# A change to a kernel

A Trainium2 kernel in raw Bass. Each change is traced through the code before it is run; then its result is given, and at the end why.

## The inputs

From the reference program:

~~~python
kernel_name = 'mk_conv_preact_d4_conv_nhwc128_r2_9071e2'
~~~

The reference program's inputs, by name, type and shape:

~~~text
x: float32 [16, 48, 48, 64]
L0_conv_Wf: float32 [64, 132]
L0_conv_bf: float32 [132]
L0_conv_k0: float32 [3, 3, 1, 64]
L0_conv_k1: float32 [5, 5, 1, 64]
L0_conv_k2: float32 [7, 7, 1, 64]
L0_conv_Wh: float32 [64, 64]
L0_conv_bh: float32 [64]
L0_conv_gamma: float32 [64]
L0_conv_beta: float32 [64]
L0_conv_Wp: float32 [64, 64]
L0_conv_bp: float32 [64]
L1_conv_ln_w: float32 [64]
L1_conv_ln_b: float32 [64]
L1_conv_w1: float32 [512, 64]
L1_conv_w2: float32 [64, 256]
L2_conv_A_kernel: float32 [64, 7, 7]
L2_conv_B_kernel: float32 [64, 7, 7]
L2_conv_gate_A_kernel: float32 [64, 7, 7]
L2_conv_gate_B_kernel: float32 [64, 7, 7]
L2_conv_W_out: float32 [64, 64]
L2_conv_b_out: float32 [64]
L3_conv_kernel: float32 [3, 3, 64, 64]
L3_conv_bias: float32 [64]
L3_conv_offset_w: float32 [3, 3, 64, 18]
L3_conv_offset_b: float32 [18]
~~~

## The kernel

This version passes the check below. Parts that the changes do not touch are left out, as marked.

~~~python
import concourse.bass as bass
from concourse import mybir
from collections import namedtuple
from contextlib import ExitStack
FP32 = mybir.dt.float32
BF16 = mybir.dt.bfloat16
I32 = mybir.dt.int32
U32 = mybir.dt.uint32
ALU = mybir.AluOpType
ACT = mybir.ActivationFunctionType
AX = mybir.AxisListType
B, H, W, C = 16, 48, 48, 64
HW = H * W
PITCH = W + 4
PP = PITCH + W
NR = H // 2
J = HW // 128
NG = C // 2
GN_N = 2.0 * HW
FP8_MAX = 448.0
ORG = 50
KS0 = (3, 5, 7)
RD0 = (1, 1, 2)
ND0 = tuple(4 * r + 2 for r in RD0)
BASE0 = (0, ND0[0], ND0[0] + ND0[1])
TL0 = sum(ND0) * PITCH
ZL0 = ORG + (sum(ND0) + 1) * PITCH + 50
ND2 = 10
TL2 = 3 * ND2 * PITCH
ZL2 = ORG + (3 * ND2 + 1) * PITCH + 50
TAB = (H + 1) * (W + 1)
# ... lines 32 to 40 stand in the diff
        self.eng.wait_ge(self.sem, self.base + self.n)
def halves(ap):
    return ap[0:W], ap[PITCH:PP]
def bc(ap, shape, axis):
    return ap.unsqueeze(axis).to_broadcast(shape)
def sems(nc, ctx, names):
    handles = [nc.alloc_semaphore(name=n) for n in names.split()]
    def give_back():
        nc.clear_and_free_semaphores(handles)
        nc.all_engine_barrier()
    ctx.callback(give_back)
    return namedtuple("Semaphores", names)(*handles)
class Tensors:
    def __init__(self, nc, ctx, ins, out):
        def sb(name, shape, dt=FP32):
            return ctx.enter_context(nc.sbuf_tensor(name, shape, dt))
        self.ins, self.out = ins, out
        self.zl0 = nc.dram_tensor("zl0", (C, ZL0), FP32).ap()
        self.zl2 = nc.dram_tensor("zl2", (C, 3, ZL2), FP32).ap()
# ... lines 60 to 64 left out
        self.ident = sb("ident", [128, 128])
# ... lines 66 to 69 left out
        self.mhalf = sb("mhalf", [128, 32])
        self.wf = sb("wf", [C + 1, 2 * C + 4])
        self.wh0 = sb("wh0", [C + 2, C])
        self.wh = sb("wh", [C + 2, 2, C])
        self.wp = sb("wp", [C + 1, C])
# ... lines 75 to 86 left out
        self.gt = sb("gt", [C, B])
def apv(t, offset, dims):
    return bass.AP(t.tensor, t.offset + offset, dims)
def phase_prep(nc, T):
    I = T.ins
    with ExitStack() as ctx:
        def sb(name, shape, dt=FP32):
            return ctx.enter_context(nc.sbuf_tensor(name, shape, dt))
        S = sems(nc, ctx, "p_load p_taps p_const p_dve p_pe p_zero p_pad p_toep")
# ... lines 96 to 151 left out
        def _(sp):
            for dst, src in taps:
                with nc.allow_non_contiguous_dma(reason="few weights"):
                    sp.dma_start(dst, src).then_inc(S.p_taps, 16)
            sp.wait_ge(S.p_const, 1)
            for dst, src in loads:
                with nc.allow_non_contiguous_dma(reason="few weights"):
                    sp.dma_start(dst, src).then_inc(S.p_load, 16)
            sp.wait_ge(S.p_const, 1)
            for i in range(7):
                h = (i - 3) % H
                slot, par = ((h - (H - 4)) // 2) % (H // 2), h % 2
                for j in range(7):
                    p = par * PITCH + W - 1 - (j - 3) % W
                    src = I["L2_conv_A_kernel"][:, i, j:j + 1].rearrange("c j -> j c")
                    with nc.allow_non_contiguous_dma(reason="few weights"):
                        sp.dma_start(T.apatch[p:p + 1, :, slot], src).then_inc(S.p_load, 16)
# ... lines 169 to 185 left out
        def _(pool):
# ... lines 187 to 198 left out
            nc.gpsimd.affine_select(out=T.ident[:, :], in_=T.ident[:, :], compare_op=ALU.not_equal, fill=1.0,
                                    base=0, pattern=[[-1, 128]], channel_multiplier=1).then_inc(S.p_const, 1)
            nc.gpsimd.affine_select(out=T.mirror[:, :], in_=T.mirror[:, :], compare_op=ALU.not_equal, fill=1.0,
                                    base=1 - W, pattern=[[1, PP]], channel_multiplier=1).then_inc(S.p_const, 1)
            pool.wait_ge(S.p_const, 4)
            nc.gpsimd.affine_select(out=T.mirror[:, :], in_=T.mirror[:, :], compare_op=ALU.not_equal, fill=1.0,
                                    base=-(2 * PITCH + W - 1), pattern=[[1, PP]], channel_multiplier=1)
            nc.gpsimd.affine_select(out=T.onesp[:, :], in_=T.onesp[:, :], compare_op=ALU.is_ge, fill=0.0,
                                    base=W - 1, pattern=[[0, PP]], channel_multiplier=-1)
            nc.gpsimd.affine_select(out=side[:, :], in_=side[:, :], compare_op=ALU.is_ge, fill=0.0,
                                    base=-PITCH, pattern=[[0, PP]], channel_multiplier=1).then_inc(S.p_const, 1)
# ... lines 210 to 212 left out
        def _(dve):
# ... lines 214 to 224 left out
            for l, k in enumerate(KS0):
# ... lines 226 to 228 left out
                dst = apv(z0[:, :], ORG + r0 * PITCH - flip * pad, [[p0, C], [-PITCH, k], [flip, k]])
                v.tensor_copy(dst, kt[l][:, :, :])
            for s in range(3):
                tap = k2[:, s, :].rearrange("p (i j) -> p i j", j=7)
                r0 = s * ND2 + 5 - 3
                for ver, (j0, n, sh) in enumerate(((0, 0, 0), (0, 3, W), (4, 3, -W))):
                    dst = apv(z2[:, :, :], ver * ZL2 + ORG + r0 * PITCH + 3, [[p2, C], [PITCH, 7], [-1, 7]])
                    v.tensor_copy(dst, tap)
                    if n:
                        dst = apv(z2[:, :, :], ver * ZL2 + ORG + r0 * PITCH + 3 - j0 - sh, [[p2, C], [PITCH, 7], [-1, n]])
# ... lines 239 to 298 left out
class GroupNorm:
    def __init__(self, nc, ctx, T, np_, tiles, tag, sq=None):
        def sb(name, shape):
            return ctx.enter_context(nc.sbuf_tensor(tag + name, shape, FP32))
        self.nc, self.T, self.np_, self.tiles = nc, T, np_, tiles
        self.sq = sb("sq", [np_, tiles, C])[:, :, :] if sq is None else sq
# ... lines 305 to 307 left out
        self.rs = sb("rs", [np_, NG])
# ... lines 309 to 311 left out
        self.squared, self.reduced, self.summed, self.var, self.rstd = \
            [ctx.enter_context(nc.semaphore(tag + n)) for n in ("squared", "reduced", "summed", "var", "rstd")]
# ... lines 314 to 323 left out
    def dve_stats(self, dve, link, xs, n):
        self.dve_sums(dve, xs, n)
        self.dve_var(dve, link, n)
        self.dve_scale(dve, link, n)
    def dve_sums(self, dve, xs, n):
        v = self.nc.vector
        v.tensor_reduce(self.red[:, 0:C], xs.rearrange("p j c -> p c j"), AX.X, ALU.add)
        dve.wait_ge(self.squared, n + 1)
        v.tensor_reduce(self.red[:, C:2 * C], self.sq.rearrange("p j c -> p c j"), AX.X, ALU.add).then_inc(self.reduced, 1)
    def dve_var(self, dve, link, n):
        v = self.nc.vector
        dve.wait_ge(self.summed, n + 1)
        link(v.tensor_reduce(self.ms[:, :], self.ps[:, :].rearrange("p (g t) -> p g t", t=2), AX.X, ALU.add))
        mean, sqm = self.ms[:, 0:NG], self.ms[:, NG:C]
        link(v.tensor_tensor(self.m2[:, :], mean, mean, ALU.mult))
        link(v.scalar_tensor_tensor(self.m2[:, :], self.m2[:, :], -1.0, sqm, ALU.mult, ALU.add))
        v.tensor_scalar(self.m2[:, :], self.m2[:, :], 0.0, 1e-5, ALU.max, ALU.add).then_inc(self.var, 1)
    def dve_scale(self, dve, link, n):
        v = self.nc.vector
        mean = self.ms[:, 0:NG]
        dve.wait_ge(self.rstd, n + 1)
        g2 = [self.np_, NG, 2]
        v.tensor_copy(self.a[:, :].rearrange("p (g t) -> p g t", t=2), bc(self.rs[:, :], g2, 2))
        link(v.scalar_tensor_tensor(self.d[:, :].rearrange("p (g t) -> p g t", t=2), bc(mean, g2, 2), -1.0,
                                    bc(self.rs[:, :], g2, 2), ALU.mult, ALU.mult))
    def rows(self, ap):
        return bc(ap[:, :], [self.np_, self.tiles, C], 1)
def pair_dma(nc, eng, tile, dram, n, sem, load):
    for h, part in enumerate(halves(tile)):
        side = dram[bass.ds(n, 1), h, :, :, :].rearrange("a w r c -> (a w) r c")
        with nc.allow_non_contiguous_dma(reason="256-byte rows"):
            eng.dma_start(part, side).then_inc(sem, 16) if load else eng.dma_start(side, part).then_inc(sem, 16)
def phase_a(nc, T):
    xd = T.ins["x"].rearrange("b (r h) w c -> b h w r c", h=2)
    qd = T.q.rearrange("b (r h w) c -> b h w r c", h=2, w=W)
    with ExitStack() as ctx:
        def sb(name, shape, dt=FP32):
            return ctx.enter_context(nc.sbuf_tensor("a_" + name, shape, dt))
        QG, CG = 8, 6
        S = sems(nc, ctx, "a_x_in0 a_x_in1 a_x_used a_ones a_xn a_dve a_xt_full a_xt_free a_q_full a_c_full a_q_free a_c_free a_q_ready a_q_out0 a_q_out1")
        x_in, q_out = (S.a_x_in0, S.a_x_in1), (S.a_q_out0, S.a_q_out1)
        gn = GroupNorm(nc, ctx, T, PP, NR, "a_gn_")
        xs = sb("xs", [PP, 2, NR, C])
        xn = sb("xn", [PP, 2, NR, C + 1])
        xt = sb("xt", [C + 1, NR, PP])
        xm = sb("xm", [C + 1, NR, PP])
        qs = sb("qs", [PP, 2, NR, C])
        pst = [ctx.enter_context(nc.psum_tensor(f"a_pst{k}", [C + 1, 4, PP], FP32)) for k in range(2)]
# ... lines 372 to 375 left out
        def _(sp):
            def load(n, u):
                sp.wait_ge(S.a_x_used, n + 1)
                pair_dma(nc, sp, xs[:, u, :, :], xd, n, x_in[u], True)
            def store(n, u):
                sp.wait_ge(S.a_q_ready, n + 1)
                pair_dma(nc, sp, qs[:, u, :, :], qd, n, q_out[u], False)
# ... lines 383 to 401 left out
        def _(act):
# ... lines 403 to 410 left out
            def products(n, i, u):
                for g in range(NR // 4):
                    act.wait_ge(S.a_xt_full, n * (NR // 4) + g + 1)
                    nc.scalar.activation(xt[:, 4 * g:4 * g + 4, :], pst[g % 2][:, :, :], ACT.Copy)
                    for h in (0, PITCH):
                        dst = apv(xm[:, :, :], 4 * g * PP + h + W - 1, [list(xm[:, :, :].ap[0]), [PP, 4], [-1, W]])
# ... lines 417 to 434 left out
        def _(dve):
# ... lines 436 to 448 left out
            def copies(n):
                for g in range(NR // CG):
                    dve.wait_ge(S.a_c_full, n * (NR // CG) + g + 1)
                    dst = T.R[:, :, bass.ds(n * NR + CG * g, CG)].rearrange("p c r -> p r c")
# ... lines 453 to 493 left out
        last = nc.tensor.matmul(ps, lhs_of(off), rhs_of(off), start=(k == 0), stop=(off == reach))
# ... lines 495 to 497 left out
def phase_b(nc, T):
# ... lines 499 to 501 left out
    with ExitStack() as ctx:
        def sb(name, shape, dt=FP32):
            return ctx.enter_context(nc.sbuf_tensor("b_" + name, shape, dt))
        S = sems(nc, ctx, "b_zero b_in0 b_c0 b_c1 b_c2 b_g0 b_g1 b_g2 b_acc b_dve b_t_free b_mean b_ctx b_mir "
# ... lines 506 to 515 left out
        psm = ctx.enter_context(nc.psum_tensor("b_psm", [PP, B, NR], FP32))
# ... lines 517 to 528 left out
        def _(sp):
            def load(c, k):
                sp.wait_ge(S.b_t_free, c + 1)
                for hi in range(2):
                    src = bass.AP(T.zl0.tensor, T.zl0.offset + ORG + PITCH * (1 - hi) - (W - 1) + c * ZL0, [[1, W], [1, TL0]])
                    sp.dma_start(halves(tt[k])[hi][:, :], src).then_inc(t_in[k], 16)
# ... lines 535 to 539 left out
        def _(pool):
# ... lines 541 to 544 left out
            with pool.Fori(0, C // 2) as i:
                for k in range(2):
                    c = 2 * i + k
                    pool.wait_ge(S.b_c0, c + 1)
                    src = T.R[:, bass.ds(c, 1), :].rearrange("p a (b r) -> p (a b) r", b=B)
                    nc.gpsimd.tensor_copy(b0[k][:, :, mid], src).then_inc(S.b_in0, 1)
        @block.tensor
        def _(pe):
# ... lines 553 to 557 left out
            def body(c, k, on):
                for l in range(3):
# ... lines 560 to 569 left out
                    src = ((b0[kk % 2], b1[kk], b2[kk])[l])
                    last = conv_mms(nc, ps[l][kk % 2][:, :, :], lambda off: lhs(kk, l, off),
                                    lambda off: src[:, :, HALO + off:HALO + off + NR], RD0[l])
                    last.then_inc((S.b_c0, S.b_c1, S.b_c2)[l], 1)
                    if l == 2:
                        pe.wait_ge(S.b_acc, NS + ch)
                        nc.tensor.matmul(psm[:, :, :], T.mirror[:, :], b2[kk][:, :, mid], start=True, stop=True).then_inc(S.b_mir, 1)
# ... lines 577 to 581 left out
            with pe.Fori(1, C // NS) as i:
# ... lines 583 to 592 left out
        def _(act):
            act.wait_ge(S.b_zero, 2 + 3 * NS)
            def body(c, k, on):
                for l in range(3):
# ... lines 597 to 601 left out
                    dst = ((b1[kk], b2[kk])[l][:, :, mid] if l < 2 else b3[kk % 2][:, :, :])
                    nc.scalar.activation(dst, ps[l][kk % 2][:, :, :], ACT.Gelu).then_inc((S.b_g0, S.b_g1, S.b_g2)[l], 1)
            steps(act, body)
            act.wait_ge(S.b_ctx, 1)
            nc.scalar.activation(T.gt[:, :], psg[:, :], ACT.Gelu, scale=2.0)
        @block.vector
        def _(dve):
            link = Link(dve, S.b_dve, 4)
            dve.sem_inc(S.b_acc, NS)
            def one(c, k):
                link.image(c)
                rc = T.R[:, bass.ds(c, 1), :].rearrange("p a (b r) -> p (a b) r", b=B)
                gate = [T.R[:, C + l, :].rearrange("p (b r) -> p b r", b=B) for l in range(3)]
                dve.wait_ge(S.b_g2, c + 1)
                nc.vector.tensor_reduce(csum[:, bass.ds(c, 1), :].rearrange("p a b -> p (a b)"), b3[k % 2][:, :, :], AX.X, ALU.add).then_inc(S.b_mean, 1)
                link(nc.vector.tensor_tensor(rc, b1[k][:, :, mid], gate[0], ALU.mult))
                dve.wait_ge(S.b_mir, c + 1)
                link(nc.vector.tensor_tensor(tmp[:, :, :], psm[:, :, :], gate[1], ALU.mult))
                link(nc.vector.tensor_tensor(rc, rc, tmp[:, :, :], ALU.add))
                link(nc.vector.tensor_tensor(tmp[:, :, :], b3[k % 2][:, :, :], gate[2], ALU.mult))
                nc.vector.tensor_tensor(rc, rc, tmp[:, :, :], ALU.add).then_inc(S.b_acc, 1)
            with dve.Fori(0, C // NS) as i:
                for k in range(NS):
                    one(NS * i + k, k)
def phase_c(nc, T):
    lay = "b (r h w) c -> b h w r c"
    xd = T.ins["x"].rearrange("b (r h) w c -> b h w r c", h=2)
    qd = T.q.rearrange(lay, h=2, w=W)
    od = T.x1.rearrange(lay, h=2, w=W)
# ... lines 631 to 650 stand in the diff
        block = ctx.enter_context(nc.Block())
# ... lines 652 to 675 stand in the diff
                sp.wait_ge(cout[u], 32 * B // 2)
        @block.gpsimd
        def _(pool):
            nc.gpsimd.memset(xs[:, :, :, :], 0.0)
# ... lines 680 to 780 stand in the diff
        def sb(name, shape, dt=FP32):
            return ctx.enter_context(nc.sbuf_tensor("l_" + name, shape, dt))
        S = sems(nc, ctx, "l_in0 l_in1 l_dve l_xn l_sqh l_var l_rstd l_hq l_ht_full l_tr_free l_tr_full l_ab_full l_relu l_fs l_gs l_g "
                          "l_gq l_o_full l_o_free l_x2 l_out0 l_out1 l_v l_e l_gl")
        lin, lout = (S.l_in0, S.l_in1), (S.l_out0, S.l_out1)
        gn = GroupNorm(nc, ctx, T, 128, J, "l_gn_")
        F = 4 * C
        xs = sb("xs", [128, 2, J, C])
        xn = sb("xn", [128, J, C])
        ex = sb("ex", [128, J, C])
        hq = sb("hq", [128, J, 2, C], BF16)
        ht = sb("ht", [128, J, 128], BF16)
        ra = sb("ra", [128, 3, F])
# ... lines 794 to 796 left out
        gt = sb("gt", [128, J, 2, 128], BF16)
        ot = sb("ot", [128, J, C])
        s1 = sb("s1", [128, J])
        s2 = sb("s2", [128, J])
        rs = sb("rs", [128, J])
# ... lines 802 to 811 left out
        def _(sp):
            def load(n, u):
                with nc.allow_non_contiguous_dma(reason="256-byte rows"):
                    sp.dma_start(xs[:, u, :, :], sd[bass.ds(n, 1), :, :, :].rearrange("a p j c -> (a p) j c")).then_inc(lin[u], 16)
            def store(n, u):
                sp.wait_ge(S.l_x2, n + 1)
                with nc.allow_non_contiguous_dma(reason="256-byte rows"):
                    sp.dma_start(od[bass.ds(n, 1), :, :, :].rearrange("a p j c -> (a p) j c"), xs[:, u, :, :]).then_inc(lout[u], 16)
            load(0, 0)
            load(1, 1)
            with sp.Fori(1, B // 2) as i:
                for u in range(2):
                    store(2 * i - 2 + u, u)
                    sp.wait_ge(lout[u], 16 * i)
                    load(2 * i + u, u)
            store(B - 2, 0)
            store(B - 1, 1)
# ... lines 829 to 831 left out
        def _(pool):
            with pool.Fori(0, B) as n:
                gn.pool_rstd(pool, n)
                pool.wait_ge(S.l_var, n + 1)
                nc.gpsimd.tensor_tensor(rs[:, :], s2[:, :], T.mhalf[:, 0:J], ALU.pow).then_inc(S.l_rstd, 1)
        @block.tensor
        def _(pe):
# ... lines 839 to 845 left out
            def image(n, u, ahead):
# ... lines 847 to 854 left out
                if ahead:
                    gn.pe_sum(pe, n + 1)
# ... lines 857 to 862 left out
                for k in range(J // 6):
                    pe.wait_ge(S.l_tr_free, n * NT + J // 6 + 2 * k + 4)
                    pe.wait_ge(S.l_o_free, n * (J // 6) + k + 1)
                    for t in range(6):
                        for m in range(6):
                            last = nc.tensor.matmul(pso[(u * (J // 6) + k) % 2][:, t, :], gt[:, 6 * k + t, m % 2, :], T.w2q[:, m // 2, m % 2, :],
# ... lines 869 to 880 left out
        def _(act):
            act.sem_inc(S.l_tr_free, 2)
            def square_h(n):
                act.wait_ge(S.l_xn, n + 1)
                nc.scalar.activation(ex[:, :, :], xn[:, :, :], ACT.Square).then_inc(S.l_sqh, 1)
            def h_out(n, u):
                for k in range(J // 6):
                    act.wait_ge(S.l_tr_full, n * NT + k + 1)
                    nc.scalar.activation(ht[:, 6 * k:6 * k + 6, :], ptr[(u * NT + k) % 2][:, :, :], ACT.Copy).then_inc(S.l_tr_free, 1)
            def image(n, i, u, ahead):
# ... lines 891 to 904 left out
                for k in range(J // 3):
                    act.wait_ge(S.l_tr_full, n * NT + J // 6 + k + 1)
                    nc.scalar.activation(gt[:, 3 * k:3 * k + 3, :, :].rearrange("p j a t -> p (j a) t"), ptr[(u * NT + J // 6 + k) % 2][:, :, :], ACT.Copy).then_inc(S.l_tr_free, 1)
# ... lines 908 to 919 left out
        def _(dve):
# ... lines 921 to 923 left out
            dve.sem_inc(gn.reduced, 1)
            dve.sem_inc(S.l_g, 3)
            dve.sem_inc(S.l_o_free, 2)
            def quantise(link, val, e, out, done=None):
# ... lines 928 to 931 left out
                last.then_inc(done, 1) if done is not None else link(last)
            shape = [128, J, C]
            def sums(n, i, u):
                link.image(n)
                dve.wait_ge(lin[u], 16 * (i + 1))
                gn.dve_sums(dve, xs[:, u, :, :], n)
                gn.dve_var(dve, link, n)
            def normalise(n, u):
                gn.dve_scale(dve, link, n)
                link(v.tensor_tensor(xn[:, :, :], xs[:, u, :, :], gn.rows(gn.a), ALU.mult))
                v.tensor_tensor(xn[:, :, :], xn[:, :, :], gn.rows(gn.d), ALU.add).then_inc(S.l_xn, 1)
# ... lines 943 to 949 left out
                v.tensor_scalar(s2[:, :], s2[:, :], 0.0, 1e-5, ALU.max, ALU.add).then_inc(S.l_var, 1)
            def h_of(n):
                link(v.tensor_tensor(xn[:, :, :], xn[:, :, :], bc(s1[:, :], shape, 2), ALU.subtract))
                dve.wait_ge(S.l_rstd, n + 1)
                link(v.tensor_tensor(xn[:, :, :], xn[:, :, :], bc(rs[:, :], shape, 2), ALU.mult))
                link(v.tensor_tensor(xn[:, :, :], xn[:, :, :], bc(T.lnw[:, :], shape, 1), ALU.mult))
                link(v.tensor_tensor(xn[:, :, :], xn[:, :, :], bc(T.lnb[:, :], shape, 1), ALU.add))
                link(v.tensor_reduce(am[:, :], xn[:, :, :], AX.X, ALU.max, apply_absolute_value=True))
# ... lines 958 to 960 left out
                link(v.tensor_tensor(xn[:, :, :], xn[:, :, :], bc(fs[:, :], shape, 2), ALU.mult))
# ... lines 962 to 968 left out
            def g_scale(n):
                glink.image(n)
                glink(v.tensor_reduce(am[:, :], g[:, :, :], AX.X, ALU.max, apply_absolute_value=True))
# ... lines 972 to 975 left out
            def g_quantised(n):
                for half in range(2):
                    part = slice(J // 2 * half, J // 2 * (half + 1))
                    dve.wait_ge(S.l_gs, 2 * n + half + 1)
                    quantise(glink, g[:, part, :], eg[:, part, :], gq[:, part, :], S.l_gq)
            def result(n, u):
                for k in range(J // 6):
                    dve.wait_ge(S.l_o_full, n * (J // 6) + k + 1)
                    v.tensor_tensor(ot[:, 6 * k:6 * k + 6, :], pso[(u * (J // 6) + k) % 2][:, :, :], bc(so[:, 6 * k:6 * k + 6], [128, 6, C], 2), ALU.mult).then_inc(S.l_o_free, 1)
                dve.wait_ge(S.l_o_free, 2 + (n + 1) * (J // 6))
                v.tensor_tensor(xs[:, u, :, :], xs[:, u, :, :], ot[:, :, :], ALU.add).then_inc(S.l_x2, 1)
            def image(n, i, u, ahead):
                g_of(n)
                if ahead:
                    sums(n + 1, i + u, 1 - u)
                g_scale(n)
                if ahead:
                    normalise(n + 1, 1 - u)
                g_quantised(n)
                if ahead:
                    h_of(n + 1)
                result(n, u)
            sums(0, 0, 0)
            normalise(0, 0)
            h_of(0)
            with dve.Fori(0, B // 2 - 1) as i:
# ... lines 1002 to 1005 left out
def phase_d0(nc, T):
    sd = T.x2.rearrange("b (r h w) c -> b h w r c", h=2, w=W)
    with ExitStack() as ctx:
        def sb(name, shape, dt=FP32):
            return ctx.enter_context(nc.sbuf_tensor("n_" + name, shape, dt))
        S = sems(nc, ctx, "n_in0 n_in1 n_used n_zero n_dve n_scaled n_done")
        x_in = (S.n_in0, S.n_in1)
        gn = GroupNorm(nc, ctx, T, PP, NR, "n_gn_")
        xs = sb("xs", [PP, 2, NR, C])
        xa = sb("xa", [PP, 2, NR, C])
        block = ctx.enter_context(nc.Block())
        @block.sync
        def _(sp):
            sp.wait_ge(S.n_zero, 1)
            with sp.Fori(0, B // 2) as i:
                for u in range(2):
                    sp.wait_ge(S.n_used, 2 * i + u + 1)
                    pair_dma(nc, sp, xs[:, u, :, :], sd, 2 * i + u, x_in[u], True)
        @block.gpsimd
        def _(pool):
            nc.gpsimd.memset(xs[:, :, :, :], 0.0).then_inc(S.n_zero, 1)
            with pool.Fori(0, B) as n:
                gn.pool_rstd(pool, n)
        @block.scalar
        def _(act):
            with act.Fori(0, B // 2) as i:
                for u in range(2):
                    act.wait_ge(x_in[u], 32 * (i + 1))
                    gn.act_square(act, xs[:, u, :, :], 2 * i + u)
        @block.vector
        def _(dve):
# ... lines 1037 to 1052 stand in the diff
                gn.pe_sum(pe, n)
def phase_d(nc, T):
    HL, HRT = 2, 4
    WD = NR + HL + HRT
    AR = 4
    with ExitStack() as ctx:
        def sb(name, shape, dt=FP32):
            return ctx.enter_context(nc.sbuf_tensor("d_" + name, shape, dt))
        S = sems(nc, ctx, "d_zero d_t_in0 d_t_in1 d_t_used d_st d_conv d_ps_free d_e d_bt d_sp d_dve d_at d_ea d_h d_abs d_exp d_exp2")
        t_in = (S.d_t_in0, S.d_t_in1)
        tt = [sb(f"t{k}", [PP, 3, ND2 * PITCH]) for k in range(2)]
        st = [sb(f"st{k}", [PP, B, WD]) for k in range(2)]
        eg = [sb(f"eg{k}", [PP, B, NR]) for k in range(2)]
        ea = [sb(f"ea{k}", [PP, B, AR]) for k in range(2)]
# ... lines 1067 to 1077 left out
        def _(sp):
            sp.wait_ge(S.d_zero, 2)
            with sp.Fori(0, C // 2) as i:
                for k in range(2):
                    c = 2 * i + k
                    sp.wait_ge(S.d_t_used, c + 1)
                    for hi in range(2):
                        for ver, w0, nw in ((0, 3, W - 6), (1, 0, 3), (2, W - 3, 3)):
                            src = bass.AP(T.zl2.tensor, T.zl2.offset + c * (3 * ZL2) + ver * ZL2 + ORG + PITCH * (1 - hi) - (W - 1) + w0,
                                          [[1, nw], [1, TL2]])
                            dst = halves(tt[k])[hi][w0:w0 + nw, :, :].rearrange("p s t -> p (s t)")
                            sp.dma_start(dst, src).then_inc(t_in[k], 16)
        @block.gpsimd
        def _(pool):
            for k in range(2):
                nc.gpsimd.memset(tt[k][:, :, :], 0.0).then_inc(S.d_zero, 1)
            with pool.Fori(0, C // 2) as i:
                for k in range(2):
                    c = 2 * i + k
                    pool.wait_ge(S.d_t_used, c + 1)
                    src = T.R[:, bass.ds(c, 1), :].rearrange("p a (b r) -> p (a b) r", b=B)
                    nc.gpsimd.tensor_copy(st[k][:, :, HL:HL + NR], src)
                    nc.gpsimd.tensor_copy(st[k][:, :, 0:HL], src[:, :, NR - HL:NR])
                    nc.gpsimd.tensor_copy(st[k][:, :, HL + NR:WD], src[:, :, 0:HRT]).then_inc(S.d_st, 1)
        @block.tensor
        def _(pe):
            pe.sem_inc(S.d_t_used, 2)
            with pe.Fori(0, C // 2) as i:
# ... lines 1106 to 1119 left out
        def _(act):
            with act.Fori(0, C // 2) as i:
# ... lines 1122 to 1175 left out
def phase_e(nc, T):
# ... lines 1177 to 1184 left out
    with ExitStack() as ctx:
        def sb(name, shape, dt=FP32):
            return ctx.enter_context(nc.sbuf_tensor("e_" + name, shape, dt))
        S = sems(nc, ctx, "e_x2_in e_x3_out e_xr_in e_table e_out e_zero e_dve e_hs e_hs_used e_t_full e_t_free e_m_full e_x3 e_xn "
# ... lines 1189 to 1192 left out
        xs = T.R[:, C:C + 4, :].rearrange("p a n -> p (a n)").rearrange("p (r c) -> p r c", c=C)
        hs = sb("hs", [PP, NR, C + 1])
        xn = sb("xn", [PP, NR, 2, C])
        gn = GroupNorm(nc, ctx, T, PP, NR, "e_gn_", sq=xn[:, :, 1, :])
# ... lines 1197 to 1215 left out
        psx = [ctx.enter_context(nc.psum_tensor(f"e_psx{k}", [128, 512], FP32)) for k in range(2)]
        psv = [ctx.enter_context(nc.psum_tensor(f"e_psv{k}", [128, 4, 128], FP32)) for k in range(2)]
        psw = ctx.enter_context(nc.psum_tensor("e_psw", [128, 2, 128], FP32))
        pso = [ctx.enter_context(nc.psum_tensor(f"e_pso{k}", [128, 6, C], FP32)) for k in range(2)]
        block = ctx.enter_context(nc.Block())
        GT, GM = NR // 4, NR // 8
        XG = 2 * GT + GM + 1
        @block.sync
        def _(sp):
            def first(n, nu):
                pair_dma(nc, sp, xs[:, :, :], x2d, n, S.e_x2_in, True)
                sp.wait_ge(S.e_x3, n + 1)
                sp.sem_inc(S.e_sp_go, 1)
                pair_dma(nc, sp, xs[:, :, :], x3d, n, S.e_x3_out, False)
                sp.wait_ge(S.e_xn, n + 1)
                sp.sem_inc(S.e_sp_go, 1)
                for dy in range(2):
                    for dx in range(2):
                        for h, part in enumerate(halves(xn)):
                            y0 = h - dy + 1
                            dst = tab[nu][1 - dx:1 - dx + W, y0:y0 + 2 * NR - 1:2, (2 * dy + dx) * C:(2 * dy + dx + 1) * C]
                            with nc.allow_non_contiguous_dma(reason="256-byte rows"):
                                sp.dma_start(dst, part[:, :, 0, :]).then_inc(S.e_table, 16)
                sp.wait_ge(S.e_x3_out, 32 * (n + 1))
                sp.sem_inc(S.e_sp_go, 1)
                sp.wait_ge(S.e_table, 128 * (n + 1))
                sp.sem_inc(S.e_sp_go, 1)
                sp.sem_inc(S.e_sv, 1)
            def second(n):
                sp.wait_ge(S.e_ot, n + 1)
                sp.sem_inc(S.e_sp_go, 1)
                with nc.allow_non_contiguous_dma(reason="256-byte rows"):
                    sp.dma_start(outd[bass.ds(n, 1), :, :, :].rearrange("a p j c -> (a p) j c"), xr[:, :, :]).then_inc(S.e_out, 16)
# ... lines 1249 to 1253 left out
            def image(n, nu):
                first(n + 1, 1 - nu)
                second(n)
                sp.wait_ge(S.e_out, 16 * (n + 1))
                sp.sem_inc(S.e_sp_go, 1)
                residual(n + 1)
# ... lines 1260 to 1279 left out
            def image(n, nu, ahead):
                pool.wait_ge(S.e_idx, n + 1)
                pool.wait_ge(S.e_sv, n + 2)
                pool.sem_inc(S.e_pool_go, 1)
                for j in range(J):
                    k = j % NBUF
                    for part, (q0, q1) in enumerate(PARTS):
                        pool.wait_ge(S.e_vw, 2 * (n * J + j) + 1 + part)
                        pool.sem_inc(S.e_pool_go, 1)
                        for q in range(q0, q1):
                            off = bass.IndirectOffsetOnAxis(ap=idx[:, nu, j * KK + q:j * KK + q + 1], axis=0)
                            nc.gpsimd.indirect_dma_start(gb[k][:, 4 * q:4 * q + 4, :].rearrange("p a c -> p (a c)"), None, T.table[nu], off)\
                                .then_inc(gin[k][part], 16)
                    if ahead and j == 5:
                        gn.pool_rstd(pool, n + 1)
# ... lines 1295 to 1301 left out
        def _(pe):
# ... lines 1303 to 1347 left out
            def image(n, nu, ahead):
                for j in range(J):
# ... lines 1350 to 1352 left out
                    for q in range(5):
                        nq = min(2, KK - 2 * q)
                        dst = psv[k][:, q, :] if q < 4 else psw[0:C, k, :]
# ... lines 1356 to 1414 left out
            def image(n, nu, ahead):
                for j in range(J):
                    k = j % 2
                    act.wait_ge(S.e_v_full, n * J + j + 3)
                    nc.scalar.activation(vt[:, :, :], psv[k][:, :, :], ACT.Copy)
                    nc.scalar.activation(vt5[0:C, :], psw[0:C, k, :], ACT.Copy).then_inc(S.e_v_free, 1)
                    if ahead:
                        piece(n + 1, j)
# ... lines 1423 to 1515 left out
            def result(n, nu, m):
                if m == 0:
                    dve.wait_ge(S.e_xr_in, 16 * (n + 1))
                dve.wait_ge(S.e_o_full, n * (J // 6) + m + 1)
                v.tensor_tensor(xr[:, 6 * m:6 * m + 6, :], xr[:, 6 * m:6 * m + 6, :], pso[(3 * nu + m) % 2][:, :, :], ALU.add)\
                    .then_inc(S.e_o_free, 1)
                dve.wait_ge(S.e_o_free, n * (J // 6) + m + 3)
# ... lines 1523 to 1531 left out
        T = Tensors(nc, ctx, ins, out)
# ... lines 1533 to 1561 left out
~~~

## The check

Each version is built for the chip and then run in the instruction-level simulator with its race detector on. The run must end, and the outputs must be finite and agree with the reference within bounds. A version can fail by a data race, a semaphore race, a deadlock, NaN or inf, wrong values, a read of memory that it has not written, or a refusal by the build. The simulator fills memory that was never written with NaN and refuses most reads of bytes that still belong to an earlier tile.

## Change 1, to the kernel above

~~~diff
--- before.py
+++ after.py
@@ -32,9 +32,8 @@
 class Link:
     def __init__(self, eng, sem, per):
         self.eng, self.sem, self.per, self.base, self.n = eng, sem, per, 0, 0
-    def image(self, index):
-        assert self.n in (0, self.per), (self.n, self.per)
-        self.base, self.n = index * self.per, 0
+    def image(self, index, done=0):
+        self.base, self.n = index * self.per, done
     def __call__(self, ins):
         self.n += 1
         ins.then_inc(self.sem, 1)
@@ -631,20 +630,20 @@
     with ExitStack() as ctx:
         def sb(name, shape, dt=FP32):
             return ctx.enter_context(nc.sbuf_tensor("c_" + name, shape, dt))
-        S = sems(nc, ctx, "c_in0 c_in1 c_ones c_cs c_cs_used c_t_full c_t_free c_gw c_gwc c_gwr c_m_full c_m_free c_xo c_sq "
+        S = sems(nc, ctx, "c_x_in0 c_x_in1 c_q_in0 c_q_in1 c_ones c_cs c_cs_used c_t_full c_t_free c_gw c_gwc c_gwr c_m_full c_m_free c_xo c_sq "
                           "c_var c_rstd c_dve c_aug c_u_full c_u_free c_o_full c_o_free c_x1 c_out0 c_out1")
-        cin, cout = (S.c_in0, S.c_in1), (S.c_out0, S.c_out1)
+        x_in, q_in, cout = (S.c_x_in0, S.c_x_in1), (S.c_q_in0, S.c_q_in1), (S.c_out0, S.c_out1)
         xs = sb("xs", [PP, 2, NR, C])
         qs = sb("qs", [PP, 2, NR, C])
         cs = sb("cs", [PP, NR, C + 2])
         ct = sb("ct", [C + 2, NR, PP])
-        xo = sb("xo", [PP, NR, C + 1])
+        xo = sb("xo", [PP, 2, NR, C + 1])
         xt = sb("xt", [C + 1, NR, PP])
         sq = sb("sq", [PP, NR, C])
         gw = sb("gw", [C + 2, PP])
         s1 = sb("s1", [PP, NR])
-        s2 = sb("s2", [PP, NR])
-        rs = sb("rs", [PP, NR])
+        s2 = sb("s2", [PP, 2, NR])
+        rs = sb("rs", [PP, 2, NR])
         pst = [ctx.enter_context(nc.psum_tensor(f"c_pst{k}", [C + 2, 4, PP], FP32)) for k in range(2)]
         psm = [ctx.enter_context(nc.psum_tensor(f"c_psm{k}", [PP, 8, C], FP32)) for k in range(3)]
         psw = ctx.enter_context(nc.psum_tensor("c_psw", [PP, C], FP32))
@@ -652,24 +651,23 @@
         GT, GM = NR // 4, NR // 8
         @block.sync
         def _(sp):
-            def load(n, u, first):
-                if not first:
-                    sp.wait_ge(cout[u], 32 * half[0])
-                for dst, src in ((xs, xd), (qs, qd)):
-                    pair_dma(nc, sp, dst[:, u, :, :], src, n, cin[u], True)
+            def load(n, u, which):
+                dst, src, sem = ((xs, xd, x_in), (qs, qd, q_in))[which]
+                pair_dma(nc, sp, dst[:, u, :, :], src, n, sem[u], True)
             def store(n, u):
                 sp.wait_ge(S.c_x1, n + 1)
                 pair_dma(nc, sp, xs[:, u, :, :], od, n, cout[u], False)
-            half = [None]
             sp.wait_ge(S.c_ones, 1)
-            load(0, 0, True)
-            load(1, 1, True)
+            for u in range(2):
+                load(u, u, 1)
+                load(u, u, 0)
             with sp.Fori(1, B // 2) as i:
-                half[0] = i
-                store(2 * i - 2, 0)
-                load(2 * i, 0, False)
-                store(2 * i - 1, 1)
-                load(2 * i + 1, 1, False)
+                for u in range(2):
+                    sp.wait_ge(S.c_xo, 2 * i + u - 1)
+                    load(2 * i + u, u, 1)
+                    store(2 * i + u - 2, u)
+                    sp.wait_ge(cout[u], 32 * i)
+                    load(2 * i + u, u, 0)
             store(B - 2, 0)
             store(B - 1, 1)
             for u in range(2):
@@ -680,101 +678,138 @@
             nc.gpsimd.memset(gw[:, :], 0.0)
             nc.gpsimd.memset(qs[:, :, :, :], 0.0).then_inc(S.c_ones, 1)
             nc.gpsimd.memset(cs[:, :, 1:2], 1.0).then_inc(S.c_ones, 1)
-            with pool.Fori(0, B) as n:
+            def inputs(n):
                 pool.wait_ge(S.c_cs_used, n + 1)
                 src = T.R[:, :, bass.ds(n * NR, NR)].rearrange("p c r -> p r c")
                 nc.gpsimd.tensor_copy(cs[:, :, 0:1], src[:, :, C + 3:C + 4])
                 nc.gpsimd.tensor_copy(cs[:, :, 2:C + 2], src[:, :, 0:C]).then_inc(S.c_cs, 1)
+            def rstd(n, u):
                 pool.wait_ge(S.c_var, n + 1)
-                nc.gpsimd.tensor_tensor(rs[:, :], s2[:, :], T.mhalf[0:PP, 0:NR], ALU.pow).then_inc(S.c_rstd, 1)
+                nc.gpsimd.tensor_tensor(rs[:, u, :], s2[:, u, :], T.mhalf[0:PP, 0:NR], ALU.pow).then_inc(S.c_rstd, 1)
+            inputs(0)
+            with pool.Fori(0, B // 2 - 1) as i:
+                for u in range(2):
+                    inputs(2 * i + u + 1)
+                    rstd(2 * i + u, u)
+            inputs(B - 1)
+            rstd(B - 2, 0)
+            rstd(B - 1, 1)
         @block.tensor
         def _(pe):
             pe.sem_inc(S.c_cs_used, 1)
             pe.wait_ge(S.c_ones, 2)
-            with pe.Fori(0, B // 2) as i:
-                for u in range(2):
-                    n = 2 * i + u
-                    pe.wait_ge(S.c_gwc, n + 1)
-                    nc.tensor.matmul(psw[:, :], gw[:, :], T.wh0[:, :], start=True, stop=True).then_inc(S.c_gw, 1)
-                    pe.wait_ge(S.c_cs, n + 1)
-                    for g in range(GT):
-                        pe.wait_ge(S.c_t_free, 2 * n * GT + g + 1)
-                        for k in range(4):
-                            last = nc.tensor.transpose(pst[g % 2][:, k, :], cs[:, 4 * g + k, :], T.ident[0:PP, 0:PP])
-                        last.then_inc(S.c_t_full, 1)
-                    pe.wait_ge(S.c_t_full, (2 * n + 1) * GT)
-                    pe.sem_inc(S.c_cs_used, 1)
-                    pe.wait_ge(S.c_gwr, n + 1)
-                    for g in range(GM):
-                        pe.wait_ge(S.c_t_free, 2 * n * GT + 2 * g + 4)
-                        pe.wait_ge(S.c_m_free, 2 * n * GM + g + 1)
-                        for k in range(8):
-                            last = nc.tensor.matmul(psm[g][:, k, :], ct[:, 8 * g + k, :], T.wh[:, u, :], start=True, stop=True)
-                        last.then_inc(S.c_m_full, 1)
-                    pe.wait_ge(S.c_aug, n + 1)
-                    for g in range(GT):
-                        pe.wait_ge(S.c_t_free, (2 * n + 1) * GT + g + 1)
-                        for k in range(4):
-                            last = nc.tensor.transpose(pst[g % 2][0:C + 1, k, :], xo[:, 4 * g + k, :], T.ident[0:PP, 0:PP])
-                        last.then_inc(S.c_t_full, 1)
-                    for g in range(GM):
-                        pe.wait_ge(S.c_t_free, (2 * n + 1) * GT + 2 * g + 4)
-                        pe.wait_ge(S.c_m_free, (2 * n + 1) * GM + g + 1)
-                        for k in range(8):
-                            last = nc.tensor.matmul(psm[g][:, k, :], xt[:, 8 * g + k, :], T.wp[:, :], start=True, stop=True)
-                        last.then_inc(S.c_m_full, 1)
+            def first(n, u, turn):
+                pe.wait_ge(S.c_gwc, n + 1)
+                nc.tensor.matmul(psw[:, :], gw[:, :], T.wh0[:, :], start=True, stop=True).then_inc(S.c_gw, 1)
+                pe.wait_ge(S.c_cs, n + 1)
+                for g in range(GT):
+                    pe.wait_ge(S.c_t_free, turn * GT + g + 1)
+                    for k in range(4):
+                        last = nc.tensor.transpose(pst[g % 2][:, k, :], cs[:, 4 * g + k, :], T.ident[0:PP, 0:PP])
+                    last.then_inc(S.c_t_full, 1)
+                pe.wait_ge(S.c_t_full, (turn + 1) * GT)
+                pe.sem_inc(S.c_cs_used, 1)
+                pe.wait_ge(S.c_gwr, n + 1)
+                for g in range(GM):
+                    pe.wait_ge(S.c_t_free, turn * GT + 2 * g + 4)
+                    pe.wait_ge(S.c_m_free, turn * GM + g + 1)
+                    for k in range(8):
+                        last = nc.tensor.matmul(psm[g][:, k, :], ct[:, 8 * g + k, :], T.wh[:, u, :], start=True, stop=True)
+                    last.then_inc(S.c_m_full, 1)
+            def second(n, u, turn):
+                pe.wait_ge(S.c_aug, n + 1)
+                for g in range(GT):
+                    pe.wait_ge(S.c_t_free, turn * GT + g + 1)
+                    for k in range(4):
+                        last = nc.tensor.transpose(pst[g % 2][0:C + 1, k, :], xo[:, u, 4 * g + k, :], T.ident[0:PP, 0:PP])
+                    last.then_inc(S.c_t_full, 1)
+                for g in range(GM):
+                    pe.wait_ge(S.c_t_free, turn * GT + 2 * g + 4)
+                    pe.wait_ge(S.c_m_free, turn * GM + g + 1)
+                    for k in range(8):
+                        last = nc.tensor.matmul(psm[g][:, k, :], xt[:, 8 * g + k, :], T.wp[:, :], start=True, stop=True)
+                    last.then_inc(S.c_m_full, 1)
+            first(0, 0, 0)
+            with pe.Fori(0, B // 2 - 1) as i:
+                for u in range(2):
+                    first(2 * i + u + 1, 1 - u, 4 * i + 2 * u + 1)
+                    second(2 * i + u, u, 4 * i + 2 * u + 2)
+            first(B - 1, 1, 2 * B - 3)
+            second(B - 2, 0, 2 * B - 2)
+            second(B - 1, 1, 2 * B - 1)
         @block.scalar
         def _(act):
             act.sem_inc(S.c_t_free, 2)
             act.wait_ge(S.c_ones, 1)
-            with act.Fori(0, B // 2) as i:
-                for u in range(2):
-                    n = 2 * i + u
-                    nc.scalar.activation(gw[0:C, 0:1], T.gt[:, bass.ds(n, 1)], ACT.Copy).then_inc(S.c_gwc, 1)
-                    act.wait_ge(S.c_gw, n + 1)
-                    nc.scalar.activation(T.wh[0:1, u, :], psw[0:1, :], ACT.Copy).then_inc(S.c_gwr, 1)
-                    for g in range(GT):
-                        act.wait_ge(S.c_t_full, 2 * n * GT + g + 1)
-                        nc.scalar.activation(ct[:, 4 * g:4 * g + 4, :], pst[g % 2][:, :, :], ACT.Copy).then_inc(S.c_t_free, 1)
-                    act.wait_ge(S.c_xo, n + 1)
-                    nc.scalar.activation(sq[:, :, :], xo[:, :, 0:C], ACT.Square).then_inc(S.c_sq, 1)
-                    for g in range(GT):
-                        act.wait_ge(S.c_t_full, (2 * n + 1) * GT + g + 1)
-                        nc.scalar.activation(xt[:, 4 * g:4 * g + 4, :], pst[g % 2][0:C + 1, :, :], ACT.Copy).then_inc(S.c_t_free, 1)
+            def first(n, u, turn):
+                nc.scalar.activation(gw[0:C, 0:1], T.gt[:, bass.ds(n, 1)], ACT.Copy).then_inc(S.c_gwc, 1)
+                act.wait_ge(S.c_gw, n + 1)
+                nc.scalar.activation(T.wh[0:1, u, :], psw[0:1, :], ACT.Copy).then_inc(S.c_gwr, 1)
+                for g in range(GT):
+                    act.wait_ge(S.c_t_full, turn * GT + g + 1)
+                    nc.scalar.activation(ct[:, 4 * g:4 * g + 4, :], pst[g % 2][:, :, :], ACT.Copy).then_inc(S.c_t_free, 1)
+                act.wait_ge(S.c_xo, n + 1)
+                nc.scalar.activation(sq[:, :, :], xo[:, u, :, 0:C], ACT.Square).then_inc(S.c_sq, 1)
+            def second(n, turn):
+                for g in range(GT):
+                    act.wait_ge(S.c_t_full, turn * GT + g + 1)
+                    nc.scalar.activation(xt[:, 4 * g:4 * g + 4, :], pst[g % 2][0:C + 1, :, :], ACT.Copy).then_inc(S.c_t_free, 1)
+            first(0, 0, 0)
+            with act.Fori(0, B // 2 - 1) as i:
+                for u in range(2):
+                    first(2 * i + u + 1, 1 - u, 4 * i + 2 * u + 1)
+                    second(2 * i + u, 4 * i + 2 * u + 2)
+            first(B - 1, 1, 2 * B - 3)
+            second(B - 2, 2 * B - 2)
+            second(B - 1, 2 * B - 1)
         @block.vector
         def _(dve):
             v = nc.vector
-            link = Link(dve, S.c_dve, 8)
+            link = Link(dve, S.c_dve, 4)
             dve.sem_inc(S.c_m_free, 3)
-            with dve.Fori(0, B // 2) as i:
-                for u in range(2):
-                    n = 2 * i + u
-                    link.image(n)
-                    dve.wait_ge(cin[u], 64 * (i + 1))
-                    for g in range(GM):
-                        dve.wait_ge(S.c_m_full, 2 * n * GM + g + 1)
-                        last = v.tensor_tensor(xo[:, 8 * g:8 * g + 8, 0:C], qs[:, u, 8 * g:8 * g + 8, :], psm[g][:, :, :], ALU.mult)
-                        last.then_inc(S.c_m_free, 1)
-                    dve.wait_ge(S.c_m_free, 3 + (2 * n + 1) * GM)
-                    dve.sem_inc(S.c_xo, 1)
-                    v.tensor_reduce(s1[:, :], xo[:, :, 0:C], AX.X, ALU.add)
-                    dve.wait_ge(S.c_sq, n + 1)
-                    link(v.tensor_reduce(s2[:, :], sq[:, :, :], AX.X, ALU.add))
-                    link(v.tensor_scalar(s1[:, :], s1[:, :], 1.0 / C, None, ALU.mult))
-                    link(v.tensor_tensor(s1[:, :], s1[:, :], s1[:, :], ALU.mult))
-                    link(v.scalar_tensor_tensor(s2[:, :], s2[:, :], 1.0 / C, s1[:, :], ALU.mult, ALU.subtract))
-                    v.tensor_scalar(s2[:, :], s2[:, :], 0.0, 1e-3, ALU.max, ALU.add).then_inc(S.c_var, 1)
-                    dve.wait_ge(S.c_rstd, n + 1)
-                    v.tensor_tensor(xo[:, :, C], s2[:, :], rs[:, :], ALU.mult).then_inc(S.c_aug, 1)
-                    for g in range(GM):
-                        dve.wait_ge(S.c_m_full, (2 * n + 1) * GM + g + 1)
-                        t = sq[:, 8 * g:8 * g + 8, :]
-                        link(v.tensor_tensor(t, psm[g][:, :, :], bc(rs[:, 8 * g:8 * g + 8], [PP, 8, C], 2), ALU.mult))
-                        last = v.tensor_tensor(xs[:, u, 8 * g:8 * g + 8, :], xs[:, u, 8 * g:8 * g + 8, :], t, ALU.add)
-                        last.then_inc(S.c_m_free, 1)
-                    link(v.memset(s1[:, 0:1], 0.0))
-                    dve.wait_ge(S.c_m_free, 3 + (2 * n + 2) * GM)
-                    dve.sem_inc(S.c_x1, 1)
+            def x_out(n, i, u, turn):
+                dve.wait_ge(q_in[u], 32 * (i + 1))
+                for g in range(GM):
+                    dve.wait_ge(S.c_m_full, turn * GM + g + 1)
+                    v.tensor_tensor(xo[:, u, 8 * g:8 * g + 8, 0:C], qs[:, u, 8 * g:8 * g + 8, :], psm[g][:, :, :], ALU.mult)\
+                        .then_inc(S.c_m_free, 1)
+                dve.wait_ge(S.c_m_free, 3 + (turn + 1) * GM)
+                dve.sem_inc(S.c_xo, 1)
+            def variance(n, u):
+                link.image(n)
+                v.tensor_reduce(s1[:, :], xo[:, u, :, 0:C], AX.X, ALU.add)
+                dve.wait_ge(S.c_sq, n + 1)
+                link(v.tensor_reduce(s2[:, u, :], sq[:, :, :], AX.X, ALU.add))
+                link(v.tensor_scalar(s1[:, :], s1[:, :], 1.0 / C, None, ALU.mult))
+                link(v.tensor_tensor(s1[:, :], s1[:, :], s1[:, :], ALU.mult))
+                link(v.scalar_tensor_tensor(s2[:, u, :], s2[:, u, :], 1.0 / C, s1[:, :], ALU.mult, ALU.subtract))
+                v.tensor_scalar(s2[:, u, :], s2[:, u, :], 0.0, 1e-3, ALU.max, ALU.add).then_inc(S.c_var, 1)
+            def std(n, u):
+                dve.wait_ge(S.c_rstd, n + 1)
+                v.tensor_tensor(xo[:, u, :, C], s2[:, u, :], rs[:, u, :], ALU.mult).then_inc(S.c_aug, 1)
+            def result(n, i, u, turn):
+                dve.wait_ge(x_in[u], 32 * (i + 1))
+                for g in range(GM):
+                    dve.wait_ge(S.c_m_full, turn * GM + g + 1)
+                    v.tensor_tensor(sq[:, 8 * g:8 * g + 8, :], psm[g][:, :, :], bc(rs[:, u, 8 * g:8 * g + 8], [PP, 8, C], 2), ALU.mult)\
+                        .then_inc(S.c_m_free, 1)
+                dve.wait_ge(S.c_m_free, 3 + (turn + 1) * GM)
+                v.tensor_tensor(xs[:, u, :, :], xs[:, u, :, :], sq[:, :, :], ALU.add).then_inc(S.c_x1, 1)
+                dve.wait_ge(S.c_x1, n + 1)
+            x_out(0, 0, 0, 0)
+            variance(0, 0)
+            with dve.Fori(0, B // 2 - 1) as i:
+                for u in range(2):
+                    x_out(2 * i + u + 1, i + u, 1 - u, 4 * i + 2 * u + 1)
+                    std(2 * i + u, u)
+                    variance(2 * i + u + 1, 1 - u)
+                    result(2 * i + u, i, u, 4 * i + 2 * u + 2)
+            x_out(B - 1, B // 2 - 1, 1, 2 * B - 3)
+            std(B - 2, 0)
+            variance(B - 1, 1)
+            result(B - 2, B // 2 - 1, 0, 2 * B - 2)
+            std(B - 1, 1)
+            result(B - 1, B // 2 - 1, 1, 2 * B - 1)
 def phase_l1(nc, T):
     sd, od = (t.rearrange("b (j p) c -> b p j c", p=128) for t in (T.x1, T.x2))
     with ExitStack() as ctx:
@@ -1037,16 +1072,30 @@
             link = Link(dve, S.n_dve, 4)
             dve.sem_inc(gn.reduced, 1)
             dve.sem_inc(S.n_used, 2)
-            with dve.Fori(0, B // 2) as i:
-                for u in range(2):
-                    n = 2 * i + u
-                    link.image(n)
-                    dve.wait_ge(x_in[u], 32 * (i + 1))
-                    gn.dve_stats(dve, link, xs[:, u, :, :], n)
-                    nc.vector.tensor_tensor(xa[:, u, :, :], xs[:, u, :, :], gn.rows(gn.a), ALU.mult).then_inc(S.n_used, 1)
-                    dve.wait_ge(S.n_used, n + 3)
-                    dst = T.R[:, 0:C, bass.ds(n * NR, NR)].rearrange("p c r -> p r c")
-                    nc.vector.tensor_tensor(dst, xa[:, u, :, :], gn.rows(gn.d), ALU.add).then_inc(S.n_done, 1)
+            def sums(n, i, u):
+                dve.wait_ge(x_in[u], 32 * (i + 1))
+                gn.dve_sums(dve, xs[:, u, :, :], n)
+            def image(n, i, u, ahead):
+                if ahead:
+                    sums(n + 1, i + u, 1 - u)
+                link.image(n, 3)
+                gn.dve_scale(dve, link, n)
+                nc.vector.tensor_tensor(xa[:, u, :, :], xs[:, u, :, :], gn.rows(gn.a), ALU.mult).then_inc(S.n_used, 1)
+                if ahead:
+                    link.image(n + 1)
+                    gn.dve_var(dve, link, n + 1)
+                dve.wait_ge(S.n_used, n + 3)
+                dst = T.R[:, 0:C, bass.ds(n * NR, NR)].rearrange("p c r -> p r c")
+                nc.vector.tensor_tensor(dst, xa[:, u, :, :], gn.rows(gn.d), ALU.add).then_inc(S.n_done, 1)
+                dve.wait_ge(S.n_done, n + 1)
+            link.image(0)
+            sums(0, 0, 0)
+            gn.dve_var(dve, link, 0)
+            with dve.Fori(0, B // 2 - 1) as i:
+                for u in range(2):
+                    image(2 * i + u, i, u, True)
+            image(B - 2, B // 2 - 1, 0, True)
+            image(B - 1, B // 2 - 1, 1, False)
         @block.tensor
         def _(pe):
             with pe.Fori(0, B) as n:
~~~

### Trace

1. Hunks, in order.
 - `Link.image`: the assert goes and a `done` start count arrives.
 - `phase_c` names: `c_in*` splits into `c_x_in*` and `c_q_in*`. `xo`, `s2`, `rs` get two slots.
 - SP: q and x load separately, gated by `c_xo` and `cout`.
 - Pool: `inputs(n+1)` runs ahead of `rstd(n)`.
 - PE and ACT: `first(n+1)` runs before `second(n)`, counted by `turn`, over `pst`, `psm`, `psw`, `ct`, `xt`.
 - DVE: `x_out`, `variance`, `std`, `result`; the link period goes 8 to 4.
 - `phase_d0` DVE: `sums(n+1)`, scale(n), `xa`, var(n+1), final add.

2. Do the turns agree on all engines? PE: first(0)=0, first(1)=1, second(0)=2, first(2)=3, second(1)=4. At i=6, u=1: first(14)=27, second(13)=28. Tail: 29, 30, 31. ACT uses the same numbers. DVE: x_out(0)=0, x_out(1)=1, result(0)=2, x_out(2)=3, tail 29, 30, 31. All match.

3. `pst`: GT=6, `c_t_free` starts at 2. Turn 3, g=0 waits for 19, which is 17 copies, ending with turn 2, g=4, the last user of `pst[0]`. Matmuls at turn 3, g=0 wait for 22, or 20 copies, so both `ct` groups are present. `psm`: GM=3, `c_m_free` starts at 3. Turn 3, g=0 waits for 10, or 7 consumptions, so `psm[0]` of turn 2 has been read. The last, turn 31, g=2 waits for 96, or 93, which is turn 30's g=2. Both rings hold.

4. Can ACT overwrite `ct` or `xt` under matmuls? The copy waits for `c_t_full` of a later transpose, and the Trainium skill's TensorE page says MATMULs complete in program order, so the earlier matmuls are done. `gw` is rewritten after `c_gw` of the prior image; `psw` is rewritten after the next `c_gwc`, issued behind the ACT read on a strict FIFO. `T.wh[0:1, u]` for n+2 waits for `c_gw` n+3, behind first(n)'s matmuls. Closed.

5. Single `sq` has several users. For n=0: ACT Square(1) waits for `c_xo` 2, incremented after variance(0), whose `sq` reduce is linked. variance(1) waits for `c_sq` 2 and links its reduce; then result(0) writes `sq`, waits for `c_m_free` 3+9=12, adds into `xs` and waits for `c_x1` 1. Square(2) needs `c_xo` 3, from x_out(2), after result(0). Later trips repeat this, and in the tail result(14) follows variance(15), with no Square left. Ordered.

6. `xo[u]`: does x_out(2) overwrite readers of image 0? Square(0) closed by `c_sq` in variance(0). The `s1` reduce precedes linked instructions that waited. The transposes of second(0) precede ACT copies, matmuls and `c_m_full`, which result(0) waited for. std(0) writes column C while Square reads 0:C only. PE reads column C after `c_aug`.

7. `s2[u]`, `rs[u]`: std(n) waits for `c_rstd`, which follows Pool's read and `c_var`. variance(n+2) is behind result(n), whose matmuls followed `c_aug`, so std(n) has read. Pool writes `rs[u]` for n+2 after `c_var` n+3, behind result(n)'s reads closed by `c_m_free`. Shared `s1` has its last reader linked, so the removed memset guards nothing more. Link values: 4 per variance, base 4n, so 1..4, 5..8, up to 61..64.

8. SP at i=1, u=0: `c_xo` 1 means x_out(0) has finished with `qs[0]`. At i=7, u=1: 14, x_out(13) done, load 15. store(2i+u-2) waits for `c_x1`; `cout[u]` 32i equals i stores of two DMAs; x then reloads. DVE thresholds: x_out(1) waits for `q_in[1]` 32, x_out(2) for `q_in[0]` 64, x_out(15) 256; result(14) and result(15) 256. No later load on a semaphore is in flight before its earlier wait, since `c_xo` and `c_x1` gate it. The skill's warning about two DMAs sharing one semaphore is met, because each wait takes the whole pair. The final `cout` is 256 = 8 stores times 32.

9. Deadlock? ACT first(0) ends on `c_xo` 1, needing first(0) only from PE. PE first(1) needs ACT first(1), which follows. DVE: variance(0) gets Square(0); x_out(1) gets PE first(1); std(0) needs Pool rstd(0), behind inputs(1), which needs `c_cs_used` 2 from first(0). PE second(0) waits for `c_aug` 1, given by std(0). variance(1) needs Square(1), released by `c_xo` 2 before ACT second(0). result(0) needs second(0), which needs ACT second(0). PE first(2) waits for `c_m_free` from result(0). ACT first(2) does not precede second(0). Tail: Pool inputs(15), rstd(14), rstd(15) against std(14), variance(15), std(15): each has its producer ahead. No cycle.

10. Space and initial bytes. `phase_c` grows by 6240+192 B to about 69 KiB, beside `T.R`, 68*384*4 = 104448 B. The remaining tables are partly left out, but the printed ones are small, and `phase_l1` holds several larger buffers. `x_out` writes every row of `xo`; the pad rows of `xs` and `qs` come from memsets before `c_ones`. PSUM tensors are unchanged.

11. `phase_d0` link counts: var(0) 1, 2, 3; `link.image(0, 3)` makes scale(0) 4; var(1) 5, 6, 7; scale(1) 8. The last scale is 64. The assert's removal is needed and harmless.

12. `phase_d0` buffers. sums(n+1) rewrites `red` after var(n) waited for `summed` n+1. PE rewrites `ps` after `reduced` from sums(n+1), behind var(n)'s linked read. var(n+1) writes `ms` and `m2` after scale(n) waited for `rstd` and linked `d`'s read of the mean; `rs` is read by then too. `gn.a` is rewritten after `n_used` n+3, and `gn.d` and `xa` after `n_done` n+1. The bodies of `act_square`, `pe_sum` and `pool_rstd` are left out; their index sequence does not change.

13. `phase_d0` loads: load(n+1) needs `n_used` n+2, given by the xa multiply of n-1, before sums(n+1). Its threshold: n=0 waits for `x_in[1]` 32, n=1 for `x_in[0]` 64, n=14 for `x_in[1]` 256. `xs[u]` reloads after the multiply, and ACT's read is closed by `squared`. No circular wait.

14. Operands: `xo[:, u, :, C]`, `s2[:, u, :]` and `rs[:, u, :]` are all [PP, NR]; Pool touches SBUF only. Legal.

15. Nothing found fails. The riskiest access is result(n) reusing the single `sq` between Square(n+1) and Square(n+2); it is closed by the `c_sq` wait in `variance(n+1)` and by `dve.wait_ge(S.c_x1, n + 1)` ahead of the next `c_xo`. The forecast is a pass, with residual doubt in the unseen helper bodies.

Verdict before the run: it passes the check (chance of passing: 90 in 100).

### Result

The version passed the check.

## Why change 1 passed

A near version failed with a data race:

~~~text
RaceCondition: Single-core race (core 0)
READ(n_gn_a) without proper synchronization with prior op WRITE(n_gn_a) which is DVE instruction #1974, but this READ is only synchronized with DVE instructions through #1971.
Prior Instruction I-6066 : DVE TensorCopy wait:S[n_gn_rstd]>=R[DVE_tmp_6063] out=[dt.float32@n_gn_a_set:[[64, 100], [1, 64]]] in=[dt.float32@n_gn_rs_set:[[32, 100], [1, 32], [0, 2]]] 
Current Instruction I-6069 : DVE TensorTensor wait:S[n_dve]>=4 out=[dt.float32@n_xa_set:[[3072, 100], [1, 1536]]] in=[dt.float32@n_xs_set:[[3072, 100], [1, 1536]], dt.float32@n_gn_a_set:[[64, 100], [0, 24], [1, 64]]] op=AluOpType.mult  update:S[n_used]++1
~~~

From that version to this one:

~~~diff
--- before.py
+++ after.py
@@ -33,7 +33,6 @@
     def __init__(self, eng, sem, per):
         self.eng, self.sem, self.per, self.base, self.n = eng, sem, per, 0, 0
-    def image(self, index):
-        assert self.n in (0, self.per), (self.n, self.per)
-        self.base, self.n = index * self.per, 0
+    def image(self, index, done=0):
+        self.base, self.n = index * self.per, done
     def __call__(self, ins):
         self.n += 1
@@ -1080,4 +1079,5 @@
                 if ahead:
                     sums(n + 1, i + u, 1 - u)
+                link.image(n, 3)
                 gn.dve_scale(dve, link, n)
                 nc.vector.tensor_tensor(xa[:, u, :, :], xs[:, u, :, :], gn.rows(gn.a), ALU.mult).then_inc(S.n_used, 1)
~~~

The weakest place is the wait in `gn.dve_scale` inside `phase_d0`. The copy into `gn.a` carries no increment of its own. The multiply into `xa` is ordered only by the `link` on the following write of `gn.d`.

`Link` keeps `base` as Python state while the builder traces the `Fori` body once. `link.image(n, 3)` rebuilds the base as `4 * n` from the loop variable and counts the three links of `dve_var`, so each wait is 4n + 4: 4 for n=0, 12 for n=2, 64 for n=15.

In the near version nothing resets the base at the top of the body, so the u=0 scale inherits base 0 from `link.image(0)`. Its wait becomes the constant in the message: `wait:S[n_dve]>=4` on I-6069. That suffices for image 0. At n=2 the semaphore already stands at 11 before the `gn.d` write, so the wait holds nothing, and the read of `n_gn_a` is synchronised only through #1971 while the write is #1974. The trip is not named; likely n=2.

The rule behind the message is that a DVE read needs a wait or an explicit drain covering the DVE write. The Trainium skill's VectorE page agrees: the DRAIN does not make a same-engine read-after-write safe. The new `done` argument and the dropped assert let `image` be called at count 3.

On a chip. No chip run of this version is shown, and a pass in the simulator leaves that open.

The trace in hindsight. Step 11 decided it: scale(0) 4, var(1) 5 to 7, scale(1) 8, last 64 all recount. It did not ask what base a body traced once would carry without that call, and step 12 checked when `gn.a` is rewritten but not its read after the copy. Step 15 chose `sq` as riskiest, whereas the near version broke at `gn.a`.

Step 10 is false in "about 69 KiB": the printed `phase_c` tensors sum to 69616 B, 68.0 KiB. Its size for `T.R` rests on left-out lines, as does step 12 for `act_square`, `pe_sum` and `pool_rstd`. The pass settles the doubt of step 12 for the simulator only.

To carry over. When a software-pipelined `Fori` body splits one image's waits across trips, check that every wait threshold held in a Python helper is recomputed from the loop variable before its first use in the body, because the body is traced once.
